# Splitting the chunk normalisation on the vector engine into four scheduled steps, with the norms stage moved later in the slot timeline

A Trainium2 kernel in raw Bass, reviewed for correctness before it was run.

## The reference

~~~python
import numpy as np
import jax
import jax.numpy as jnp
def _softmax(x, axis=-1):
    return jax.nn.softmax(x, axis=axis)
def _gelu(x):
    return jax.nn.gelu(x, approximate=True)
def _silu(x):
    return jax.nn.silu(x)
def _sigmoid(x):
    return jax.nn.sigmoid(x)
def _layernorm(x, axis=-1, eps=1e-05):
    m = jnp.mean(x, axis=axis, keepdims=True)
    v = jnp.var(x, axis=axis, keepdims=True)
    return (x - m) / jnp.sqrt(v + eps)
def _scatter_add(tgt, idx, src, axis=0):
    return tgt.at[idx].add(src)
def _segment_sum(src, seg, n):
    return jax.ops.segment_sum(src, seg, n)
kernel_name = 'mk_conv_attn_hybrid_d2_conv_nchw256_r4_55dfe7'
def setup_inputs(seed: int=0):
    np.random.seed(seed)
    _w = jnp.asarray
    def _rec_inputs():
        import jax
        import jax.numpy as jnp
        _gk = jax.random.key(seed)
        x = -0.0002091 + 1 * jax.random.normal(jax.random.fold_in(_gk, 1), (32, 64, 56, 56), jnp.float32)
        return x
    x = _rec_inputs()
    def _L0_conv_setup():
        import jax, jax.numpy as jnp
        import numpy as np
        key = jax.random.key(seed)
        k1, k2 = jax.random.split(key)
        x = jax.random.normal(k1, (32, 64, 56, 56), dtype=jnp.float32)
        fan_in = 64 * 3 * 3
        bound = 1.0 / np.sqrt(fan_in)
        weight = jax.random.uniform(k2, (64, 64, 3, 3), dtype=jnp.float32, minval=-bound, maxval=bound)
        return {'x': x, 'weight': weight}
    _L0_conv_all = _L0_conv_setup()
    _L0_conv_in = {k: v for k, v in _L0_conv_all.items() if k in ('weight',)}
    del _L0_conv_all
    def _L1_attn_setup():
        import jax, jax.numpy as jnp
        import numpy as np
        B, S, D, U = (8, 512, 64, 32)
        key = jax.random.key(seed)
        ks = jax.random.split(key, 5)
        inputs = jax.random.normal(ks[0], (B, S, D), dtype=jnp.float32)
        W_q = jax.random.normal(ks[1], (D, U), dtype=jnp.float32) * (1.0 / np.sqrt(D))
        W_k = jax.random.normal(ks[2], (D, U), dtype=jnp.float32) * (1.0 / np.sqrt(D))
        W_v = jax.random.normal(ks[3], (D, U), dtype=jnp.float32) * (1.0 / np.sqrt(D))
        W_o = jax.random.normal(ks[4], (U, D), dtype=jnp.float32) * (1.0 / np.sqrt(U))
        b_o = jnp.zeros((D,), dtype=jnp.float32)
        return {'inputs': inputs, 'W_q': W_q, 'W_k': W_k, 'W_v': W_v, 'W_o': W_o, 'b_o': b_o}
    _L1_attn_all = _L1_attn_setup()
    _L1_attn_in = {k: v for k, v in _L1_attn_all.items() if k in ('W_q', 'W_k', 'W_v', 'W_o', 'b_o')}
    del _L1_attn_all
    def _L1_ffn_setup():
        import jax, jax.numpy as jnp
        import numpy as np
        BN_EPS = 0.001
        def _bn(h, g, b, m, v):
            return g * (h - m) * jax.lax.rsqrt(v + BN_EPS) + b
        key = jax.random.key(seed)
        ks = jax.random.split(key, 8)
        B, F, Df = (64, 16, 64)
        E, H, D = (8, 64, 64)
        s1 = 1.0 / np.sqrt(Df)
        s2 = 1.0 / np.sqrt(H)
        return {'x': jax.random.normal(ks[0], (B, F, Df), jnp.float32), 'Wr': jax.random.normal(ks[1], (Df, E), jnp.float32) * s1, 'br': jnp.zeros((E,), jnp.float32), 'W1': jax.random.normal(ks[2], (E, Df, H), jnp.float32) * s1, 'b1': jnp.zeros((E, H), jnp.float32), 'g1': jnp.ones((E, H), jnp.float32), 'be1': jnp.zeros((E, H), jnp.float32), 'm1': jnp.zeros((E, H), jnp.float32), 'v1': jnp.ones((E, H), jnp.float32), 'W2': jax.random.normal(ks[3], (E, H, H), jnp.float32) * s2, 'b2': jnp.zeros((E, H), jnp.float32), 'g2': jnp.ones((E, H), jnp.float32), 'be2': jnp.zeros((E, H), jnp.float32), 'm2': jnp.zeros((E, H), jnp.float32), 'v2': jnp.ones((E, H), jnp.float32), 'Wo': jax.random.normal(ks[4], (E, H, D), jnp.float32) * s2, 'bo': jnp.zeros((E, D), jnp.float32)}
    _L1_ffn_all = _L1_ffn_setup()
    _L1_ffn_in = {k: v for k, v in _L1_ffn_all.items() if k in ('Wr', 'br', 'W1', 'b1', 'g1', 'be1', 'm1', 'v1', 'W2', 'b2', 'g2', 'be2', 'm2', 'v2', 'Wo', 'bo')}
    del _L1_ffn_all
    return {'x': x, 'L0_conv_weight': _L0_conv_in['weight'], 'L1_attn_W_q': _L1_attn_in['W_q'], 'L1_attn_W_k': _L1_attn_in['W_k'], 'L1_attn_W_v': _L1_attn_in['W_v'], 'L1_attn_W_o': _L1_attn_in['W_o'], 'L1_attn_b_o': _L1_attn_in['b_o'], 'L1_ffn_Wr': _L1_ffn_in['Wr'], 'L1_ffn_br': _L1_ffn_in['br'], 'L1_ffn_W1': _L1_ffn_in['W1'], 'L1_ffn_b1': _L1_ffn_in['b1'], 'L1_ffn_g1': _L1_ffn_in['g1'], 'L1_ffn_be1': _L1_ffn_in['be1'], 'L1_ffn_m1': _L1_ffn_in['m1'], 'L1_ffn_v1': _L1_ffn_in['v1'], 'L1_ffn_W2': _L1_ffn_in['W2'], 'L1_ffn_b2': _L1_ffn_in['b2'], 'L1_ffn_g2': _L1_ffn_in['g2'], 'L1_ffn_be2': _L1_ffn_in['be2'], 'L1_ffn_m2': _L1_ffn_in['m2'], 'L1_ffn_v2': _L1_ffn_in['v2'], 'L1_ffn_Wo': _L1_ffn_in['Wo'], 'L1_ffn_bo': _L1_ffn_in['bo']}
def reference(x, L0_conv_weight, L1_attn_W_q, L1_attn_W_k, L1_attn_W_v, L1_attn_W_o, L1_attn_b_o, L1_ffn_Wr, L1_ffn_br, L1_ffn_W1, L1_ffn_b1, L1_ffn_g1, L1_ffn_be1, L1_ffn_m1, L1_ffn_v1, L1_ffn_W2, L1_ffn_b2, L1_ffn_g2, L1_ffn_be2, L1_ffn_m2, L1_ffn_v2, L1_ffn_Wo, L1_ffn_bo):
    import jax
    import jax.numpy as jnp
    def _L0_conv_ref(x, weight):
        import jax, jax.numpy as jnp
        import numpy as np
        bw = jnp.sign(weight)
        out = jax.lax.conv_general_dilated(x, bw, window_strides=(1, 1), padding=((1, 1), (1, 1)), dimension_numbers=('NCHW', 'OIHW', 'NCHW'))
        return out
    def _L1_attn_ref(inputs, W_q, W_k, W_v, W_o, b_o):
        import jax, jax.numpy as jnp
        import numpy as np
        B, S, D, U = (8, 512, 64, 32)
        Q = jnp.einsum('bsd,du->bsu', inputs, W_q)
        K = jnp.einsum('bsd,du->bsu', inputs, W_k)
        V = jnp.einsum('bsd,du->bsu', inputs, W_v)
        scale = 1.0 / jnp.sqrt(jnp.asarray(U, dtype=inputs.dtype))
        attn = jnp.einsum('bqu,bku->bqk', Q, K) * scale
        w = jax.nn.softmax(attn, axis=-1)
        out = jnp.einsum('bqk,bku->bqu', w, V)
        return jnp.einsum('bsu,ud->bsd', out, W_o) + b_o + inputs
    def _L1_ffn_ref(x, Wr, br, W1, b1, g1, be1, m1, v1, W2, b2, g2, be2, m2, v2, Wo, bo):
        import jax, jax.numpy as jnp
        import numpy as np
        BN_EPS = 0.001
        def _bn(h, g, b, m, v):
            return g * (h - m) * jax.lax.rsqrt(v + BN_EPS) + b
        feat = jnp.mean(x, axis=0)
        w = jax.nn.softmax(feat @ Wr + br, axis=-1)
        h = jnp.einsum('bfd,edh->bfeh', x, W1) + b1
        h = jax.nn.relu(_bn(h, g1, be1, m1, v1))
        h = jnp.einsum('bfeh,ehk->bfek', h, W2) + b2
        h = jax.nn.relu(_bn(h, g2, be2, m2, v2))
        y = jnp.einsum('bfeh,ehd->bfed', h, Wo) + bo
        return jnp.einsum('bfed,fe->bfd', y, w)
    def _gn(v, G=32, eps=1e-05):
        B_, C_, H_, W_ = v.shape
        g = v.reshape(B_, G, C_ // G, H_, W_)
        m = jnp.mean(g, axis=(2, 3, 4), keepdims=True)
        s = jnp.var(g, axis=(2, 3, 4), keepdims=True)
        return ((g - m) / jnp.sqrt(s + eps)).reshape(v.shape)
    def _ln_c(v, eps=1e-06):
        m = jnp.mean(v, axis=1, keepdims=True)
        s = jnp.var(v, axis=1, keepdims=True)
        return (v - m) / jnp.sqrt(s + eps)
    def _ln_t(v, eps=1e-05):
        m = jnp.mean(v, axis=-1, keepdims=True)
        s = jnp.var(v, axis=-1, keepdims=True)
        return (v - m) / jnp.sqrt(s + eps)
    def _to_tokens(v):
        B_, C_, H_, W_ = v.shape
        return v.reshape(B_, C_, H_ * W_).transpose(0, 2, 1)
    def _from_tokens(t, like):
        B_, C_, H_, W_ = like.shape
        return t.transpose(0, 2, 1).reshape(B_, C_, H_, W_)
    x = x + _L0_conv_ref(_gn(x), L0_conv_weight)
    t = _to_tokens(x)
    t = t + _L1_attn_ref(_ln_t(t), L1_attn_W_q, L1_attn_W_k, L1_attn_W_v, L1_attn_W_o, L1_attn_b_o)
    t = t + _L1_ffn_ref(_ln_t(t), L1_ffn_Wr, L1_ffn_br, L1_ffn_W1, L1_ffn_b1, L1_ffn_g1, L1_ffn_be1, L1_ffn_m1, L1_ffn_v1, L1_ffn_W2, L1_ffn_b2, L1_ffn_g2, L1_ffn_be2, L1_ffn_m2, L1_ffn_v2, L1_ffn_Wo, L1_ffn_bo)
    x = _from_tokens(t, x)
    return x
_drawn_inputs = setup_inputs
def setup_inputs(seed=0):
    import zlib
    import numpy as np
    out = dict(_drawn_inputs(seed))
    spreads = {'L1_attn_b_o': (0.0, 0.8),
     'L1_ffn_br': (0.0, 0.8),
     'L1_ffn_b1': (0.0, 0.8),
     'L1_ffn_g1': (1.0, 0.6),
     'L1_ffn_be1': (0.0, 0.8),
     'L1_ffn_m1': (0.0, 0.8),
     'L1_ffn_v1': (1.0, 0.6),
     'L1_ffn_b2': (0.0, 2.0),
     'L1_ffn_g2': (1.0, 0.6),
     'L1_ffn_be2': (0.0, 2.0),
     'L1_ffn_m2': (0.0, 2.0),
     'L1_ffn_v2': (1.0, 0.6),
     'L1_ffn_bo': (0.0, 2.0)}
    factors = {'L1_attn_W_q': 8.0,
     'L1_attn_W_k': 8.0,
     'L1_attn_W_v': 8.0,
     'L1_attn_W_o': 8.0,
     'L1_ffn_Wr': 8.0,
     'L1_ffn_W1': 8.0,
     'L1_ffn_W2': 8.0,
     'L1_ffn_Wo': 7.396}
    for name, (base, spread) in spreads.items():
        noise = np.random.default_rng([zlib.crc32(name.encode()), seed]).standard_normal(out[name].shape)
        drawn = base * np.exp(spread * noise) if base else spread * noise
        out[name] = jnp.asarray(drawn.astype(out[name].dtype))
    for name, factor in factors.items():
        out[name] = (out[name] * factor).astype(out[name].dtype)
    return out
~~~

## The kernel before

This version passed the check below.

Parts that the change does not touch are left out, as marked.

~~~python
import numpy as np
import concourse.bass as bass
from concourse import mybir
from contextlib import ExitStack
F32, F32R = mybir.dt.float32, mybir.dt.float32r
ALU, ACT, AX = mybir.AluOpType, mybir.ActivationFunctionType, mybir.AxisListType
P = 128
C = 64
HW = 56
PAIRS = HW // 2
HALF = PAIRS * HW
S = 2 * HALF
U = 32
HID, EXP = 64, 8
EP = EXP // 2
CH = 4
CW = HALF // CH
CP = PAIRS // CH
QC = 8
QW = HALF // QC
KB = -(-S // P)
SP = KB * P
MC = 7
MW = S // MC
KS = 3 * U
MR = 4
NMR = -(-KB // MR)
AHEAD = 5
PADW = HW + 2
RB = -(-HALF // P)
RW = RB * P
SCALE = 1.0 / float(np.sqrt(U))
N_M0 = 4 * CH + AHEAD * MR * MC + AHEAD
N_M = 4 * CH + KB * MC + NMR
STEPS = KB + 1
SLOT = QC * STEPS
CONV_AT, NORMS_AT, STATS_AT = 3, 8, 85
def timeline(lag):
    order = []
    for c in range(QC):
        for k in range(0, KB, 2):
            order.append((c * STEPS + k, "attend", "score", (c, k)))
            if k + 1 < KB:
                order.append((c * STEPS + k + 1, "attend", "score", (c, k + 1)))
            order.append((c * STEPS + k + 3.1, "attend", "value", (c, k)))
        end, stage = ((c + 1) * STEPS, "attend") if c + 1 < QC else (0, "norms")
        order.append((end + 1.5, stage, "gather", (c,)))
        order.append((end + 4 + lag, stage, "project", (c,)))
    at = NORMS_AT
    for kind, q in (("mean", 0), ("mean", 1), ("var", 0), ("mean", 2), ("var", 1), ("mean", 3), ("var", 2), ("var", 3)):
        order.append((at + lag, "norms", kind, (q,)))
        if kind == "var":
            order.append((at + 5 + lag, "norms", "hi", (q,)))
        at += 2.5
    order += [(STATS_AT + 2.5 * m, "normalize", "stats", (m,)) for m in range(MC)]
    at = STATS_AT + 2.5 * MC
    order += [(at + 1, "normalize", "moments", ()), (at + 5 + lag, "normalize", "pair", ()), (at + 8 + lag, "normalize", "shift", ())]
    order += [(at + 12 + 4 * r + lag, "normalize", "pad", (r,)) for r in range(CH)]
    at = CONV_AT
    for kind, q in (("conv", 0), ("mean", 0), ("conv", 1), ("var", 0), ("mean", 1), ("conv", 2), ("var", 1), ("mean", 2),
                    ("conv", 3), ("var", 2), ("mean", 3), ("var", 3)):
        order.append((at + lag, "prepare", kind, (q,)))
        if kind == "var":
            order += [(at + 7 + 2 * n, "prepare", "proj", (q, n)) for n in range(4)]
        at += 3
    order += [(at + 5 + 3 * n + lag, "prepare", "values", (n,)) for n in range(2)]
    border = at + 12
    ahead = AHEAD * MR
    for b in range(KB):
        start, blocks, places, stage = (border, ahead, SLOT - 6 - border, "prepare") if b < ahead else (0.5, KB - ahead, border - 6, "attend")
        for m in range(MC):
            place = start + (b % ahead * MC + m) * places / (blocks * MC)
            order.append((place, stage, "max", (b, m)))
        if b % MR == MR - 1 or b == KB - 1:
            order.append((place + 1.3, stage, "blockmax", (b // MR,)))
            order.append((place + 2.6, stage, "negate", (b // MR,)))
            order.append((place + 4.2, stage, "row", (b // MR,)))
    return sorted(order, key=lambda entry: entry[0])
def rows_needed(c):
    return -(-(c + 1) * 2 * QW // (P * MR))
class Place:
    def __init__(self, slot, use, after):
        self.slot, self.use, self.after = slot, use, after
    def m(self, n):
        return n if self.slot is None else self.slot.count(N_M, N_M0 + n)
    def bank(self):
        return (self.use + (0 if self.slot is None else self.slot.c * N_M + N_M0)) % 2
class Image:
    def __init__(self, c, t=None):
        self.c, self.t, self.parity = c, t, c % 2
    def count(self, per, n):
        return self.c * per + n if self.t is None else self.t * (2 * per) + (self.c * per + n)
    def number(self):
        return self.c if self.t is None else self.t * 2 + self.c
def wait(engine, semaphore, value):
    if not isinstance(value, int) or value > 0:
        engine.wait_ge(semaphore, value)
def wait_apart(engine, semaphore, value, passed):
    wait(engine, semaphore, value)
    engine.sem_inc(passed, 1)
def walk(engine, images, lag, step):
    order = timeline(lag)
    def slot(normalize, prepare, attend, norms):
        stages = {"normalize": normalize, "prepare": prepare, "attend": attend, "norms": norms}
        uses, after = {}, {}
# ... lines 106 to 130 left out
def attention_phase(nc, images, x, conv_w, w_q, w_k, w_v, w_o, b_o, ident_in, block_in, pair_in, t2_dram, hi_dram, lo_dram, ident, feat):
# ... lines 132 to 134 left out
    with ctx:
        def sb(name, shape, dt=F32):
            return ctx.enter_context(nc.sbuf_tensor(name, shape, dt))
        def sem(name):
            return ctx.enter_context(nc.semaphore(name))
# ... lines 140 to 170 left out
        pb = [ctx.enter_context(nc.psum_tensor(f"bank{j}", [P, 512], F32)) for j in range(8)]
# ... lines 172 to 183 left out
        negmax_ready, row_done, row_ready = sem("negmax_ready"), sem("row_done"), sem("row_ready")
        s_done, p_ready, o_done, o_saved, proj_done, t2_ready = (sem(n) for n in ("s_done", "p_ready", "o_done", "o_saved", "proj_done", "t2_ready"))
        mean2_done, cent2_ready, sq2_ready, var2_done, rln2_ready, rstd2_ready, xn2_ready, feat_ready, hi_ready, lo_ready = (
            sem(n) for n in ("mean2_done", "cent2_ready", "sq2_ready", "var2_done", "rln2_ready", "rstd2_ready", "xn2_ready", "feat_ready", "hi_ready", "lo_ready"))
        t2_stored, hi_stored, lo_stored = sem("t2_stored"), sem("hi_stored"), sem("lo_stored")
        def proj_cols(tile, part, q, n):
            if n < 2:
                return tile[part, 0:S].rearrange("p (c a i) -> p c a i", a=2, i=QW)[:, q * CW // QW:(q + 1) * CW // QW, n, :]
            return tile[part, (n - 2) * HALF + q * CW:(n - 2) * HALF + (q + 1) * CW]
        def piece(tile, q):
            return tile[:, q * CW:(q + 1) * CW]
        with nc.Block() as block1:
            @block1.sync
            def _(sp):
                def load(dst, src):
                    sp.dma_start(dst, src).then_inc(loaded_w, 16)
                sp.dma_start(conv_raw[:], conv_w.rearrange("o i a b -> o i (a b)")).then_inc(conv_loaded, 16)
                load(ident[:], ident_in)
                load(block[:], block_in)
                load(pair[:], pair_in)
                for h in range(2):
                    rows = slice(h * C, (h + 1) * C)
                    for r in range(4):
                        load(wq_st[rows, r, :], w_q)
                        load(wk_st[rows, r, :], w_k)
                    load(wv_st[rows, :], w_v)
                    load(bo_col[rows, :], b_o.rearrange("(c a) -> c a", a=1))
                sp.wait_ge(fills_done, 1)
                load(wo_st[0:U, :], w_o)
                load(wo_st[C:C + U, :], w_o)
                def fetch(image):
                    n = image.number()
                    if image.c or image.t is not None:
                        sp.wait_ge(pad_hi, image.count(CH, 0))
                        sp.wait_ge(pad_lo, image.count(CH, 0))
                        sp.wait_ge(tres_ready, image.count(CH, 0))
                    src = x_flat[bass.ds(n, 1)].rearrange("i c n -> (i c) n")
                    for h in range(2):
                        sp.dma_start(xin[h * C:(h + 1) * C, :], src).then_inc(x_loaded, 16)
                    for h in range(2):
                        sp.dma_start(xpk[h * C:(h + 1) * C, :].rearrange("c (r w) -> c r w", w=HW),
                                     x_rows[bass.ds(n, 1), h].rearrange("i c r w -> (i c) r w")).then_inc(xpk_loaded, 16)
                def store(image):
                    n, par = image.number(), image.parity
                    def to(dram):
                        return dram[bass.ds(n, 1)].rearrange("i a c n -> (i a c) n")
                    sp.wait_ge(t2_ready, image.count(3 * QC, 3 * QC))
                    sp.dma_start(to(t2_dram), t2[:, par, :]).then_inc(t2_stored, 16)
                    sp.wait_ge(hi_ready, image.count(CH, CH))
                    sp.dma_start(to(hi_dram), hi[:].bitcast(F32)).then_inc(hi_stored, 16)
                    sp.wait_ge(lo_ready, image.count(CH, CH))
                    sp.dma_start(to(lo_dram), lo[:].bitcast(F32)).then_inc(lo_stored, 16)
                fetch(Image(0))
                fetch(Image(1))
                fetch(Image(2))
                store(Image(0))
                fetch(Image(3))
                store(Image(1))
                loops = (images - 4) // 2
                with sp.Fori(0, loops) as t:
                    for j in range(2):
                        fetch(Image(4 + j, t))
                        store(Image(2 + j, t))
                store(Image(images - 2))
                store(Image(images - 1))
                sp.wait_ge(t2_stored, 16 * images)
                sp.wait_ge(hi_stored, 16 * images)
                sp.wait_ge(lo_stored, 16 * images)
            @block1.gpsimd
            def _(gp):
# ... lines 254 to 268 left out
                gp.wait_ge(fills_done, 3)
                def step(stage, kind, im, place, *a):
                    if kind == "pad":
                        r, = a
                        rows = slice(r * HW // CH, (r + 1) * HW // CH)
                        cols = slice(r * S // CH, (r + 1) * S // CH)
                        wait_apart(gp, pad_hi, im.count(CH, r + 1), pool_passed)
                        gp.tensor_scalar(xin[:, cols], xin[:, cols], gs[:, 0:1], gb[:, 0:1], ALU.mult, ALU.add).then_inc(pool_chain, 1)
                        gp.wait_ge(pool_chain, im.count(CH, 1 + r))
                        inner = pad[C:P, 1 + rows.start:1 + rows.stop, 1:1 + HW]
                        gp.tensor_tensor(inner, xin[C:P, cols].rearrange("c (h w) -> c h w", w=HW), inner.bitcast(F32), ALU.subtract).then_inc(pad_lo, 1)
                        gp.wait_ge(pad_lo, im.count(CH, r + 1))
                    elif (stage, kind) == ("prepare", "var"):
                        q, = a
                        gp.wait_ge(rstd_ready, im.count(CH, q + 1))
                        gp.tensor_tensor(piece(xn, q), piece(xn, q), rstd[:, q % 2, :], ALU.mult).then_inc(xn_ready, 1)
                        gp.wait_ge(xn_ready, im.count(CH, q + 1))
                        gp.tensor_tensor(piece(base[:, im.parity, :], q), piece(tres, q), piece(xn, q), ALU.add).then_inc(base_ready, 1)
                    elif (stage, kind) == ("norms", "var"):
                        q, = a
                        gp.wait_ge(rstd2_ready, im.count(CH, q + 1))
                        gp.tensor_tensor(piece(xn2, q), piece(xn2, q), rstd2[:, q % 2, :], ALU.mult).then_inc(xn2_ready, 1)
                        gp.wait_ge(xn2_ready, im.count(CH, q + 1))
                        gp.tensor_tensor(piece(feat, q), piece(feat, q), piece(xn2, q), ALU.add).then_inc(feat_ready, 1)
                        gp.wait_ge(hi_ready, im.count(CH, q + 1))
                        if q == 0:
# ... lines 295 to 298 left out
            def _(dve):
# ... lines 300 to 322 left out
                def step(stage, kind, im, place, *a):
# ... lines 324 to 333 left out
                    elif kind == "negate":
                        r, = a
                        blocks = slice(r * MR, min((r + 1) * MR, KB))
                        dve.wait_ge(negmax_ready, im.count(2 * NMR, 2 * r + 1))
                        v.tensor_scalar(neg_max[:, KS + blocks.start:KS + blocks.stop], block_max[:, blocks], -1.0, None, ALU.mult).then_inc(negmax_ready, 1)
                    elif kind == "row":
                        r, = a
                        n0, n1 = r * MR * P, min((r + 1) * MR * P, S)
                        dve.wait_ge(m_done, place.m(place.use + 1))
                        v.tensor_copy(qs[par][KS:KS + 1, n0:n1], m_bank[place.bank()][KS:KS + 1, 0:n1 - n0]).then_inc(m_used, 1)
                    elif stage == "normalize":
                        if kind == "stats":
# ... lines 346 to 349 left out
                        elif kind == "moments":
# ... lines 351 to 353 left out
                            v.tensor_copy(mv2[:, 0:1], mv[:, 0:1])
                            v.scalar_tensor_tensor(mv2[:, 1:2], mv[:, 0:1], mv[:, 0:1], mv[:, 1:2], ALU.mult, ALU.add).then_inc(moments_ready, 1)
                        elif kind == "pair":
                            dve.wait_ge(pair_done, im.count(1, 1))
                            v.tensor_copy(gm[:], x0[:, 0:2]).then_inc(dve_chain, 1)
                            dve.wait_ge(dve_chain, im.count(MC + 4, 2 + MC + 2))
                            v.tensor_tensor(gsq[:, 0:1], gm[:, 0:1], gm[:, 0:1], ALU.mult).then_inc(dve_chain, 1)
                            dve.wait_ge(dve_chain, im.count(MC + 4, 2 + MC + 3))
                            v.tensor_tensor(gvar[:, 0:1], gm[:, 1:2], gsq[:, 0:1], ALU.subtract).then_inc(gvar_ready, 1)
                        elif kind == "shift":
                            dve.wait_ge(gs_ready, im.count(1, 1))
                            v.tensor_scalar(gsq[:, 1:2], gm[:, 0:1], -1.0, None, ALU.mult).then_inc(dve_chain, 1)
                            dve.wait_ge(dve_chain, im.count(MC + 4, 2 + MC + 4))
                            v.tensor_tensor(gb[:, 0:1], gsq[:, 1:2], gs[:, 0:1], ALU.mult).then_inc(gb_ready, 1)
                    elif stage == "prepare":
                        if kind == "conv":
                            q, = a
                            if q == 0:
                                dve.wait_ge(xpk_loaded, im.count(32, 32))
                            dve.wait_ge(conv_done, im.count(CH, q + 1))
                            v.tensor_tensor(piece(tres, q), x0[:, 0:CW], piece(xpk, q), ALU.add).then_inc(tres_ready, 1)
                        elif kind == "mean":
                            q, = a
                            dve.wait_ge(mean_done, im.count(CH, q + 1))
                            v.tensor_tensor(piece(xn, q), piece(tres, q), x0[:, 0:CW], ALU.subtract).then_inc(cent_ready, 1)
                        elif kind == "proj":
                            q, n = a
                            which = (qs, ks)[n // 2][par]
                            part = slice(U, 2 * U) if n < 2 else slice(2 * U, 3 * U)
                            dst, src = proj_cols(which, part, q, n), m_bank[place.bank()][part, 0:CW]
                            if n < 2:
                                src = src.rearrange("p (c i) -> p c i", i=QW)
                            dve.wait_ge(part_hi, im.count(4 * CH, 4 * q + n + 1))
                            v.tensor_tensor(dst, src, dst.bitcast(F32), ALU.subtract).then_inc(m_used, 1)
                    elif kind == "project":
                        c, = a
                        cols = slice(c * QW, (c + 1) * QW)
                        dve.wait_ge(proj_done, im.count(QC, c + 1))
                        if c == 0 and im.c:
                            wait(dve, t2_stored, im.count(16, -16))
                        v.reciprocal(rden[:], x1[:, QW:2 * QW]).then_inc(t2_ready, 1)
                        dve.wait_ge(t2_ready, im.count(3 * QC, 3 * c + 1))
                        v.tensor_tensor(onorm[:], x1[:, 0:QW], rden[:], ALU.mult).then_inc(t2_ready, 1)
                        dve.wait_ge(t2_ready, im.count(3 * QC, 3 * c + 2))
                        v.scalar_tensor_tensor(t2[:, par, cols], onorm[:], bo_col[:, 0:1], base[:, par, cols], ALU.add, ALU.add).then_inc(t2_ready, 1)
                    elif stage == "norms" and kind == "mean":
                        q, = a
                        if q == 0:
                            wait(dve, lo_ready, im.count(CH, 0))
                        dve.wait_ge(mean2_done, im.count(CH, q + 1))
                        v.tensor_tensor(piece(xn2, q), piece(t2[:, par, :], q), x1[:, 0:CW], ALU.subtract).then_inc(cent2_ready, 1)
                walk(dve, images, 0.0, step)
            @block1.scalar
            def _(act):
                s = nc.scalar
                act.preload_act_table_set("natural_log_exp_and_others")
                act.wait_ge(fills_done, 3)
                def step(stage, kind, im, place, *a):
                    par = im.parity
                    if stage == "normalize":
                        if kind == "pair":
                            act.wait_ge(gvar_ready, im.count(1, 1))
                            s.activation(gln[:, 0:1], gvar[:, 0:1], ACT.Ln, bias=eps5[:]).then_inc(gln_ready, 1)
                            act.wait_ge(gln_ready, im.count(1, 1))
                            s.activation(gs[:, 0:1], gln[:, 0:1], ACT.Exp, scale=-0.5).then_inc(gs_ready, 1)
                        elif kind == "pad":
                            r, = a
                            if r == 0:
                                act.wait_ge(gb_ready, im.count(1, 1))
                                wait(act, conv_done, im.count(CH, 0))
                            rows = slice(1 + r * HW // CH, 1 + (r + 1) * HW // CH)
                            cols = slice(r * S // CH, (r + 1) * S // CH)
                            s.activation(pad[:, rows, 1:1 + HW], xin[:, cols].rearrange("c (h w) -> c h w", w=HW), ACT.Identity,
                                         bias=gb[:, 0:1], scale=gs[:, 0:1]).then_inc(pad_hi, 1)
                    elif stage == "prepare":
                        if kind == "mean":
                            q, = a
# ... lines 431 to 438 left out
                        elif kind == "proj":
                            q, n = a
                            src = m_bank[place.bank()][0:KS, 0:CW]
                            if n < 2:
                                src = src.rearrange("p (c i) -> p c i", i=QW)
                            act.wait_ge(m_done, place.m(place.use + 1))
                            s.activation(proj_cols((qs, ks)[n // 2][par], slice(0, KS), q, n), src, ACT.Copy).then_inc(part_hi, 1)
                        elif kind == "values":
                            n, = a
                            act.wait_ge(v_done, im.count(2, n + 1))
                            b0, b1 = (0, 13) if n == 0 else (13, KB - 1)
                            last = s.activation(vs[par][:, b0:b1, 0:U], x0[:, 0:(b1 - b0) * U].rearrange("p (b u) -> p b u", u=U), ACT.Copy)
                            if n == 1:
                                last = s.activation(vs[par][0:S - b1 * P, b1, 0:U], x0[0:S - b1 * P, (b1 - b0) * U:(b1 - b0 + 1) * U], ACT.Copy)
                            last.then_inc(v_ready, 1)
                    elif kind == "score":
                        c, k = a
                        n = c * KB + k
                        act.wait_ge(s_done, im.count(QC * KB, n + 1))
                        s.activation(probs[:, n % 4, :], s_bank[n % 3][:, 0:2 * QW], ACT.Exp, scale=SCALE).then_inc(p_ready, 1)
                    elif kind == "gather":
                        c, = a
                        act.wait_ge(o_done, im.count(QC, c + 1))
                        s.activation(osb[:, c % 2, :], o_bank[:, 0:2 * QW], ACT.Copy).then_inc(o_saved, 1)
                    elif stage == "norms":
                        q, = a
                        if kind == "mean":
                            act.wait_ge(cent2_ready, im.count(CH, q + 1))
                            s.activation(sq2[:, q % 2, :], piece(xn2, q), ACT.Square).then_inc(sq2_ready, 1)
                        elif kind == "var":
                            act.wait_ge(var2_done, im.count(CH, q + 1))
                            s.activation(rstd2[:, q % 2, :], x1[:, 0:CW], ACT.Ln, bias=eps5[:]).then_inc(rln2_ready, 1)
                            act.wait_ge(rln2_ready, im.count(CH, q + 1))
                            s.activation(rstd2[:, q % 2, :], rstd2[:, q % 2, :], ACT.Exp, scale=-0.5).then_inc(rstd2_ready, 1)
                        elif kind == "hi":
                            act.wait_ge(xn2_ready, im.count(CH, q + 1))
                            if q == 0:
                                wait(act, hi_stored, im.count(16, 0))
                            s.activation(piece(hi, q), piece(xn2, q), ACT.Copy).then_inc(hi_ready, 1)
                walk(act, images, 2.2, step)
            @block1.tensor
            def _(pe):
                mm = nc.tensor.matmul
                pe.wait_ge(loaded_w, 16 * (3 + 2 * 10 + 2))
                pe.wait_ge(signs_ready, 1)
                for tap in range(9):
# ... lines 485 to 489 left out
                def step(stage, kind, im, place, *a):
                    par = im.parity
                    if kind == "max":
                        b, m = a
                        if (b, m) == (0, 0):
                            pe.wait_ge(m_used, place.m(place.use))
                        wait(pe, m_used, place.m(place.use - 1))
                        mm(m_bank[place.bank()][:, 0:MW], qs[par][0:KS, b * P:(b + 1) * P], ks[par][0:KS, m * MW:(m + 1) * MW], start=True, stop=True).then_inc(m_done, 1)
                    elif kind == "row":
                        r, = a
# ... lines 500 to 504 left out
                    elif kind == "score":
                        c, k = a
                        if k == 0:
                            wait(pe, m_used, place.m(place.after))
                        if k % 2 and k >= 3:
                            pe.wait_ge(p_ready, im.count(QC * KB, c * KB + k - 2))
                        mm(s_bank[(c * KB + k) % 3][:, 0:2 * QW], ks[par][0:KS + 1, k * P:(k + 1) * P], qs[par][0:KS + 1, c * 2 * QW:(c + 1) * 2 * QW],
                           start=True, stop=True).then_inc(s_done, 1)
                    elif kind == "value":
                        c, k = a
                        if k == 0:
                            wait(pe, o_saved, im.count(QC, c))
                        pe.wait_ge(p_ready, im.count(QC * KB, c * KB + min(k + 2, KB)))
                        for h in range(2):
                            half = slice(h * C, (h + 1) * C)
                            if k + 1 < KB:
                                mm(o_bank[half, 0:2 * QW], vs[par][:, k + h, :], probs[:, (c * KB + k + h) % 4, :], start=k == 0, stop=False)
                            else:
                                last = mm(o_bank[half, h * QW:(h + 1) * QW], vs[par][:, k, :], probs[:, (c * KB + k) % 4, h * QW:(h + 1) * QW], start=False, stop=True)
                        if k + 1 == KB:
                            last.then_inc(o_done, 1)
                    elif kind == "project":
                        c, = a
                        pe.wait_ge(o_saved, im.count(QC, c + 1))
                        if c == 0:
                            wait(pe, rln2_ready, im.count(CH, 0))
                        else:
                            pe.wait_ge(t2_ready, im.count(3 * QC, 3 * c - 1))
                        for n, weights in enumerate((wo_st, den_st)):
                            for h in range(2):
                                last = mm(x1[h * C:(h + 1) * C, n * QW:(n + 1) * QW], weights[:], osb[:, c % 2, h * QW:(h + 1) * QW], start=True, stop=True)
                        last.then_inc(proj_done, 1)
                    elif stage == "norms":
                        q, = a
                        if kind == "mean":
                            if q == 0:
                                pe.wait_ge(t2_ready, im.count(3 * QC, 3 * QC))
                            elif q == 1:
                                pe.wait_ge(cent2_ready, im.count(CH, 1))
                            else:
                                pe.wait_ge(rln2_ready, im.count(CH, q - 1))
                            mm(x1[:, 0:CW], block[:], piece(t2[:, par, :], q), start=True, stop=True).then_inc(mean2_done, 1)
                        elif kind == "var":
                            if q < 3:
                                pe.wait_ge(cent2_ready, im.count(CH, q + 2))
                            else:
                                pe.wait_ge(rln2_ready, im.count(CH, 3))
                            pe.wait_ge(sq2_ready, im.count(CH, q + 1))
                            mm(x1[:, 0:CW], block[:], sq2[:, q % 2, :], start=True, stop=True).then_inc(var2_done, 1)
                    elif kind == "pair":
                        pe.wait_ge(moments_ready, im.count(1, 1))
                        wait(pe, v_ready, im.count(2, 0))
                        mm(x0[:, 0:2], pair[:], mv2[:], start=True, stop=True).then_inc(pair_done, 1)
                    elif kind == "conv":
                        q, = a
                        pe.wait_ge(pad_lo, im.count(CH, min(q + 2, CH)))
                        if q == 0:
                            pe.wait_ge(gvar_ready, im.count(1, 1))
                        else:
                            pe.wait_ge(cent_ready, im.count(CH, q))
                        for r in range(4):
# ... lines 566 to 576 left out
                    elif kind == "var":
                        q, = a
                        if q < 3:
                            pe.wait_ge(tres_ready, im.count(CH, q + 2))
                        else:
                            pe.wait_ge(cent_ready, im.count(CH, CH))
                        pe.wait_ge(sq_ready, im.count(CH, q + 1))
# ... lines 584 to 612 left out
def expert_phase(nc, images, w_r, b_r, w1, b1, g1, be1, m1, v1, w2, b2, g2, be2, m2, v2, w3, b3, select_in,
# ... lines 614 to 617 left out
    with ctx:
        def sb(name, shape, dt=F32):
            return ctx.enter_context(nc.sbuf_tensor(name, shape, dt))
        def sem(name):
            return ctx.enter_context(nc.semaphore(name))
# ... lines 623 to 634 left out
        NB = 2 * RB
# ... lines 636 to 644 left out
        pb = [ctx.enter_context(nc.psum_tensor(f"ebank{j}", [P, 2, 512], F32)) for j in range(4)]
# ... lines 646 to 654 left out
        TURN_BANKS = -(-NB // 4)
        with nc.Block() as block2:
            @block2.sync
            def _(sp):
                def load(dst, src):
                    sp.dma_start(dst, src).then_inc(loaded, 16)
                load(select[:], select_in)
                for h in range(2):
# ... lines 663 to 665 left out
                    for name, src in (("b1", b1), ("g1", g1), ("be1", be1), ("m1", m1), ("v1", v1), ("b2", b2), ("g2", g2), ("be2", be2), ("m2", m2), ("v2", v2)):
                        sp.dma_start(cols[name][h * C:(h + 1) * C, :], src.rearrange("(e a) h -> a h e", a=2)[h], allow_slow_non_contiguous=True).then_inc(loaded, 16)
                load(b3f[:], b3)
                load(br_row[:], b_r.partition_broadcast(P))
                load(g2row[:], g2.rearrange("e k -> (e k)").partition_broadcast(P))
                load(v2row[:], v2.rearrange("e k -> (e k)").partition_broadcast(P))
                sp.wait_ge(filled, 1)
                for h in range(2):
                    load(w2f[h * C:(h + 1) * C, :, h * HID:(h + 1) * HID], rows_of(w2)[h])
            LOADS = 16 * (1 + 2 * 13 + 4 + 2)
# ... lines 676 to 696 left out
            def _(dve):
# ... lines 698 to 730 left out
                link(v.reciprocal(inverse[:], total[:]))
                v.tensor_tensor(gates[:], powers[:], inverse[:].rearrange("p (b e) -> p b e", e=1).broadcast_to([P, NB, EXP]), ALU.mult).then_inc(gates_ready, 1)
                for n in range(TURN_BANKS):
                    b1_, b0_ = min(4 * n + 4, NB), 4 * n
# ... lines 735 to 758 left out
        class Turn:
            def __init__(self, half, r, g=0):
                self.half, self.r, self.g = half, r, g
            def count(self, per, n):
# ... lines 763 to 774 left out
        with nc.Block() as block3:
            @block3.sync
            def _(sp):
                def body(turn):
                    for p in range(2):
                        sp.wait_ge(a_done, turn.count(2, p))
                        for j in (2 * p, 2 * p + 1):
                            sp.dma_start(xs[0:C, j, :].bitcast(F32), part(hi_dram, turn, j)).then_inc(xs_loaded, 16)
                            sp.dma_start(xs[C:P, j, :].bitcast(F32), part(lo_dram, turn, j)).then_inc(xs_loaded, 16)
                        sp.wait_ge(fin_ready, turn.count(2, p))
                        for h in range(2):
                            sp.dma_start(res[h * C:(h + 1) * C, p, :], part(t2_dram, turn, 2 * p + h)).then_inc(res_loaded, 16)
                turns(sp, None, body)
            @block3.gpsimd
            def _(gp):
                def body(turn):
                    for p in range(2):
                        gp.wait_ge(res_loaded, turn.count(64, 32 * (p + 1)))
                        if p == 0:
                            gp.wait_ge(gate_saved, turn.block_count(EP + 1, EP + 1))
                        gp.tensor_tensor(res[:, p, :], res[:, p, :], bias_w[:], ALU.add).then_inc(res_ready, 1)
                    for p in range(2):
                        gp.wait_ge(fin_ready, turn.count(2, p + 1))
# ... lines 798 to 803 left out
            def _(act):
                s = nc.scalar
                def prologue(turn):
                    act.wait_ge(fin_ready, turn.block_count(2 * groups, 0))
                    act.wait_ge(res_ready, turn.block_count(2 * groups, 0))
                    for e in range(EP + 1):
                        act.wait_ge(gate_done, turn.block_count(EP + 1, e + 1))
                        s.activation(gate_w[:, e, :] if e < EP else bias_w[:], bank4[:, e % 2, 0:CW], ACT.Copy).then_inc(gate_saved, 1)
                def body(turn):
                    for n in range(2 * EP):
# ... lines 814 to 818 left out
            def _(dve):
                v = nc.vector
                def body(turn):
                    for n in range(2 * EP):
# ... lines 823 to 826 left out
                        v.scalar_tensor_tensor(h2[:, n % 2, :, :], bank2[:, :, 0:CW], tmp["n2"][:, e:e + 1],
                                               gate_w[:, e:e + 1, :].broadcast_to([P, 2, CW]), ALU.max, ALU.mult).then_inc(h2_ready, 1)
                        if n == EP or n == 2 * EP - 1:
                            finish(turn, (n - 1) // EP if n == EP else 1)
                def finish(turn, p):
                    dve.wait_ge(c_done, turn.count(2, p + 1))
                    dve.wait_ge(res_ready, turn.count(2, p + 1))
                    if p == 0:
                        dve.wait_ge(stored, turn.count(64, 0))
                    v.tensor_tensor(fin[:, p, :], bank3[:, p, 0:CW], res[:, p, :], ALU.add).then_inc(fin_ready, 1)
                turns(dve, None, body)
            @block3.tensor
            def _(pe):
                mm = nc.tensor.matmul
                def prologue(turn):
                    for e in range(EP + 1):
                        wait_apart(pe, gate_saved, turn.block_count(EP + 1, max(e - 1, 0)), gate_passed)
                        weights = select[:, e, :] if e < EP else b3w[:].rearrange("e a c -> e (a c)")
                        mm(bank4[:, e % 2, 0:CW], weights, gates_t[:, bass.ds(turn.half * RW + turn.r * CW, CW)], start=True, stop=True).then_inc(gate_done, 1)
                def body(turn):
                    for n in range(2 * EP + 2):
# ... lines 848 to 877 left out
def build(nc, images, x, conv_w, w_q, w_k, w_v, w_o, b_o, w_r, b_r, w1, b1, g1, be1, m1, v1,
          w2, b2, g2, be2, m2, v2, w3, b3, ident_in, block_in, pair_in, select_in, out):
    t2_dram = nc.dram_tensor("t2_dram", (images, 2, C, HALF), F32).ap()
    hi_dram = nc.dram_tensor("hi_dram", (images, 2, C, HALF), F32).ap()
    lo_dram = nc.dram_tensor("lo_dram", (images, 2, C, HALF), F32).ap()
    with nc.sbuf_tensor("ident", [P, P], F32) as ident, nc.sbuf_tensor("feat", [P, RW], F32) as feat:
# ... lines 884 to 886 left out
INPUTS = ["x", "L0_conv_weight", "L1_attn_W_q", "L1_attn_W_k", "L1_attn_W_v", "L1_attn_W_o", "L1_attn_b_o", "L1_ffn_Wr", "L1_ffn_br",
# ... lines 888 to 897 left out
def kernel(**inputs):
# ... lines 899 to 902 left out
    for name, a in [(n, inputs[n]) for n in INPUTS] + list(constants().items()):
        a = np.ascontiguousarray(a)
        arrays[f"in_{name}_dram"] = a
        args.append(nc.dram_tensor(f"in_{name}_dram", a.shape, F32, kind="ExternalInput").ap())
    shape = tuple(inputs["x"].shape)
    out = nc.dram_tensor("out_dram", shape, F32, kind="ExternalOutput").ap()
# ... lines 909 to 912 left out
~~~

## The change

The softmax division after each attention chunk was one block of three chained vector-engine instructions inside the "project" step. The change keeps only the waits there and moves the arithmetic to a new "divide" step with four places on the timeline: two half-width reciprocals, the multiply, and the add of bias and residual. Other vector work can then fill the gaps between the dependent instructions. `t2_ready` now counts four per chunk, and `NORMS_AT` moves from 8 to 13 so that the second layer norm starts after the last chunk's final divide.

~~~diff
--- before.py
+++ after.py
@@ -33,9 +33,10 @@
 N_M0 = 4 * CH + AHEAD * MR * MC + AHEAD
 N_M = 4 * CH + KB * MC + NMR
 STEPS = KB + 1
 SLOT = QC * STEPS
-CONV_AT, NORMS_AT, STATS_AT = 3, 8, 85
+DVE_LAG = 0.0
+CONV_AT, NORMS_AT, STATS_AT = 3, 13, 85
 def timeline(lag):
     order = []
     for c in range(QC):
         for k in range(0, KB, 2):
@@ -45,8 +46,9 @@
             order.append((c * STEPS + k + 3.1, "attend", "value", (c, k)))
         end, stage = ((c + 1) * STEPS, "attend") if c + 1 < QC else (0, "norms")
         order.append((end + 1.5, stage, "gather", (c,)))
         order.append((end + 4 + lag, stage, "project", (c,)))
+        order += [(end + 5 + 1.4 * n + lag, stage, "divide", (c, n)) for n in range(4)]
     at = NORMS_AT
     for kind, q in (("mean", 0), ("mean", 1), ("var", 0), ("mean", 2), ("var", 1), ("mean", 3), ("var", 2), ("var", 3)):
         order.append((at + lag, "norms", kind, (q,)))
         if kind == "var":
@@ -226,9 +228,9 @@
                 def store(image):
                     n, par = image.number(), image.parity
                     def to(dram):
                         return dram[bass.ds(n, 1)].rearrange("i a c n -> (i a c) n")
-                    sp.wait_ge(t2_ready, image.count(3 * QC, 3 * QC))
+                    sp.wait_ge(t2_ready, image.count(4 * QC, 4 * QC))
                     sp.dma_start(to(t2_dram), t2[:, par, :]).then_inc(t2_stored, 16)
                     sp.wait_ge(hi_ready, image.count(CH, CH))
                     sp.dma_start(to(hi_dram), hi[:].bitcast(F32)).then_inc(hi_stored, 16)
                     sp.wait_ge(lo_ready, image.count(CH, CH))
@@ -386,24 +388,30 @@
                             dve.wait_ge(part_hi, im.count(4 * CH, 4 * q + n + 1))
                             v.tensor_tensor(dst, src, dst.bitcast(F32), ALU.subtract).then_inc(m_used, 1)
                     elif kind == "project":
                         c, = a
-                        cols = slice(c * QW, (c + 1) * QW)
                         dve.wait_ge(proj_done, im.count(QC, c + 1))
                         if c == 0 and im.c:
                             wait(dve, t2_stored, im.count(16, -16))
-                        v.reciprocal(rden[:], x1[:, QW:2 * QW]).then_inc(t2_ready, 1)
-                        dve.wait_ge(t2_ready, im.count(3 * QC, 3 * c + 1))
-                        v.tensor_tensor(onorm[:], x1[:, 0:QW], rden[:], ALU.mult).then_inc(t2_ready, 1)
-                        dve.wait_ge(t2_ready, im.count(3 * QC, 3 * c + 2))
-                        v.scalar_tensor_tensor(t2[:, par, cols], onorm[:], bo_col[:, 0:1], base[:, par, cols], ALU.add, ALU.add).then_inc(t2_ready, 1)
+                    elif kind == "divide":
+                        c, n = a
+                        cols = slice(c * QW, (c + 1) * QW)
+                        if n < 2:
+                            half = slice(n * QW // 2, (n + 1) * QW // 2)
+                            v.reciprocal(rden[:, half], x1[:, QW + half.start:QW + half.stop]).then_inc(t2_ready, 1)
+                            return
+                        dve.wait_ge(t2_ready, im.count(4 * QC, 4 * c + n))
+                        if n == 2:
+                            v.tensor_tensor(onorm[:], x1[:, 0:QW], rden[:], ALU.mult).then_inc(t2_ready, 1)
+                        else:
+                            v.scalar_tensor_tensor(t2[:, par, cols], onorm[:], bo_col[:, 0:1], base[:, par, cols], ALU.add, ALU.add).then_inc(t2_ready, 1)
                     elif stage == "norms" and kind == "mean":
                         q, = a
                         if q == 0:
                             wait(dve, lo_ready, im.count(CH, 0))
                         dve.wait_ge(mean2_done, im.count(CH, q + 1))
                         v.tensor_tensor(piece(xn2, q), piece(t2[:, par, :], q), x1[:, 0:CW], ALU.subtract).then_inc(cent2_ready, 1)
-                walk(dve, images, 0.0, step)
+                walk(dve, images, DVE_LAG, step)
             @block1.scalar
             def _(act):
                 s = nc.scalar
                 act.preload_act_table_set("natural_log_exp_and_others")
@@ -459,9 +467,9 @@
                     elif kind == "gather":
                         c, = a
                         act.wait_ge(o_done, im.count(QC, c + 1))
                         s.activation(osb[:, c % 2, :], o_bank[:, 0:2 * QW], ACT.Copy).then_inc(o_saved, 1)
-                    elif stage == "norms":
+                    elif stage == "norms" and kind != "divide":
                         q, = a
                         if kind == "mean":
                             act.wait_ge(cent2_ready, im.count(CH, q + 1))
                             s.activation(sq2[:, q % 2, :], piece(xn2, q), ACT.Square).then_inc(sq2_ready, 1)
@@ -528,18 +536,18 @@
                         pe.wait_ge(o_saved, im.count(QC, c + 1))
                         if c == 0:
                             wait(pe, rln2_ready, im.count(CH, 0))
                         else:
-                            pe.wait_ge(t2_ready, im.count(3 * QC, 3 * c - 1))
+                            pe.wait_ge(t2_ready, im.count(4 * QC, 4 * c - 1))
                         for n, weights in enumerate((wo_st, den_st)):
                             for h in range(2):
                                 last = mm(x1[h * C:(h + 1) * C, n * QW:(n + 1) * QW], weights[:], osb[:, c % 2, h * QW:(h + 1) * QW], start=True, stop=True)
                         last.then_inc(proj_done, 1)
-                    elif stage == "norms":
+                    elif stage == "norms" and kind != "divide":
                         q, = a
                         if kind == "mean":
                             if q == 0:
-                                pe.wait_ge(t2_ready, im.count(3 * QC, 3 * QC))
+                                pe.wait_ge(t2_ready, im.count(4 * QC, 4 * QC))
                             elif q == 1:
                                 pe.wait_ge(cent2_ready, im.count(CH, 1))
                             else:
                                 pe.wait_ge(rln2_ready, im.count(CH, q - 1))
~~~

## The check

The check is the build for the chip, then a run in the instruction-level simulator with its race detector on. The run must end, and the outputs must be finite and agree with the reference within bounds. The ways it can end:

A. it passes
B. a data race: two accesses to the same memory (SBUF, PSUM or DRAM) that nothing orders, a PSUM bank conflict among them
C. a semaphore race: a wait that different increments can meet, or an increment or clear that is not ordered with a wait and can change what the wait sees
D. deadlock or hang: instructions wait on each other for ever, whether the build finds the cycle, the simulator stops, or the run times out
E. NaN or inf turns up in an output or on the way
F. wrong values: finite, but they differ from the reference by more than the check allows
G. a read of memory that was never written or still holds another tile's data, or an access out of bounds
H. the build refuses the kernel: no space, an operand or instruction that the hardware rules do not allow, or a check of the builder such as low-precision accumulation
I. the chip stops the program with an error

## The review, before the run

**Counts of `t2_ready`.** Each chunk now makes four increments: two reciprocals, the multiply, and the add.
- The multiply waits for `4 * c + 2`, which covers both halves of `rden`. The add waits for `4 * c + 3`.
- PE's project waits for `4 * c - 1`, which is the multiply of chunk c-1, the last reader of `x1`.
- The store and PE's norms "mean" 0 wait for `4 * QC`. No `3 * QC` remains in the shown code. Only the vector engine increments this semaphore. Safe.

**Reuse of `rden`, `onorm` and `t2`.**
- Chunk c's reciprocals come after the vector engine itself waited for chunk c-1's multiply.
- Chunk c's multiply waits for `4 * c + 2`, which includes chunk c-1's add, the reader of `onorm`.
- The `t2_stored` wait stays in "project", ahead of every divide. Safe.

**Half-width slices.** QW is 196, so the halves are 0:98 and 98:196. The denominators are read at 196:294 and 294:392 of `x1`. Safe.

**Dispatch on other engines.** ACT and PE exclude "divide" from their `stage == "norms"` branches. In the attend stage no shown branch on PE, ACT or Pool matches it. The early `return` skips nothing. Safe.

**`base`.** Chunk 7's add runs in the next slot at place 9.2 and reads columns 1372 to 1567, in piece 3. Pool rewrites piece 3 of that parity only after the prepare "mean" 3 and "var" 3 chain, at places 33 and 36 before lag. Safe.

**Order on the timeline (least trusted).** `x1` is shared by the projections and by the norms "mean" and "var" matmuls. The norms loop places eight entries 2.5 apart starting at `NORMS_AT`:
- mean 0 at 13, mean 1 at 15.5, var 0 at 18, mean 2 at 20.5
- var 1 at 23, mean 3 at 25.5, var 2 at 28, var 3 at 30.5

`STEPS` is 26, so chunk 0's projection of the image being attended sits at `end + 4` = 26 + 4 = 30. Both entries add the same `lag` on PE, so whatever that lag is, `sorted` puts project 0 before var 3. With `NORMS_AT = 8`, var 3 stood at 25.5, safely before 30.

PE's project for c == 0 has `wait(pe, rln2_ready, im.count(CH, 0))` ahead of its matmuls. Chunk 7's project has stage "norms" and wraps to place 4 of the next slot. The norms image in a slot is therefore the one before the attended image. In the slot that attends image 1, this wait needs `rln2_ready` >= 4, meaning all four `Ln` activations of image 0's norms.

- ACT issues the fourth `Ln` after `act.wait_ge(var2_done, im.count(CH, q + 1))`, which for q = 3 needs `var2_done` >= 4.
- The fourth `var2_done` comes from PE's var 3, which now follows project 0 in PE's in-order stream.
- Vars 0, 1 and 2 (places 18, 23, 28) do complete, so `rln2_ready` stops at 3.
- PE waits for ACT, and ACT waits for a matmul queued behind PE's wait. The vector engine then sticks at project 0 on `proj_done`, and the sync engine's store of image 0 sticks on `hi_ready`.

No other engine increments either semaphore in the shown code, so nothing breaks the cycle. The Trainium skill's page on debugging hangs names an unsatisfiable set of semaphore waits as a kernel-level cause of a hang. The first slot escapes because image 0 has no norms stage beside it and its wait value is 0.

The wait also keeps project 0 from overwriting `x1` early, so the wrong order shows as a stop rather than as a race or wrong values. The left-out body of `walk` is one unseen part that bears on this order. It would have to reorder entries of the sorted list to escape.

Chances: A 3%, B 1%, C 1%, D 93%, E 0.5%, F 0.5%, G 0.5%, H 0.5%, I 0%.

Forecast: D

## The result

The version deadlocked.

~~~text
DeadlockException: Deadlock detected!
simulate(): machine quiescent with 25 timeline(s) still parked — deadlock:
  core 0 I-100: parked on SemWait { wait: SyncWait { sync_type: semaphore, id: 153, ant_name: Some("hi_ready"), wait_mode: sem_ge_imm, wait_value: Some(4), wait_reg: None }, receive_overhead_ns: 0 }
  core 0 I-11060: parked on DeviceAcquire { device: Engine { engine: PE, component: WAIT_STAGE }, role: OTHER, parts: DeviceParts { mask: 65535, mode: 0 } }
  core 0 I-11060: parked on SemWait { wait: SyncWait { sync_type: semaphore, id: 149, ant_name: Some("rln2_ready"), wait_mode: sem_ge_reg, wait_value: None, wait_reg: Some("PE_tmp_11032") }, receive_overhead_ns: 29 }
  core 0 I-11061: parked on DeviceAcquire { device: Engine { engine: PE, component: WAIT_STAGE }, role: OTHER, parts: DeviceParts { mask: 65535, mode: 0 } }
  core 0 I-11062: parked on DeviceAcquire { device: Engine { engine: PE, component: WAIT_STAGE }, role: OTHER, parts: DeviceParts { mask: 65535, mode: 0 } }
  core 0 I-11063: parked on DeviceAcquire { device: Engine { engine: PE, component: WAIT_STAGE }, role: OTHER, parts: DeviceParts { mask: 65535, mode: 0 } }
  core 0 I-11064: parked on DeviceAcquire { device: Engine { engine: PE, component: WAIT_STAGE }, role: OTHER, parts: DeviceParts { mask: 65535, mode: 0 } }
  core 0 I-11066: parked on DeviceAcquire { device: Engine { engine: PE, component: WAIT_STAGE }, role: OTHER, parts: DeviceParts { mask: 65535, mode: 0 } }
  core 0 I-1826: parked on SemWait { wait: SyncWait { sync_type: semaphore, id: 143, ant_name: Some("proj_done"), wait_mode: sem_ge_reg, wait_value: None, wait_reg: Some("DVE_tmp_1823") }, receive_overhead_ns: 11 }
  core 0 I-374: parked on SemWait { wait: SyncWait { sync_type: semaphore, id: 153, ant_name: Some("hi_ready"), wait_mode: sem_ge_reg, wait_value: None, wait_reg: Some("Pool_tmp_367") }, receive_overhead_ns: 35 }
  core 0 I-376: parked on DeviceAcquire { device: Engine { engine: Pool, component: WAIT_STAGE }, role: OTHER, parts: DeviceParts { mask: 65535, mode: 0 } }
  core 0 I-5686: parked on SemWait { wait: SyncWait { sync_type: semaphore, id: 139, ant_name: Some("s_done"), wait_mode: sem_ge_reg, wait_value: None, wait_reg: Some("Activation_tmp_5683") }, receive_overhead_ns: 8 }
  core 0 I-5688: parked on DeviceAcquire { device: Engine { engine: Activation, component: WAIT_STAGE }, role: OTHER, parts: DeviceParts { mask: 65535, mode: 0 } }
  Core 0: PE waits for ACT, ACT waits for PE.
  The program has branches, so an instruction said to be still to come may never run.
[cut]
~~~

## The repair

A later version passed the same check. Against the failing version:

~~~diff
--- before.py
+++ after.py
@@ -29,19 +29,19 @@
 PADW = HW + 2
 RB = -(-HALF // P)
 RW = RB * P
 SCALE = 1.0 / float(np.sqrt(U))
 N_M0 = 4 * CH + AHEAD * MR * MC + AHEAD
 N_M = 4 * CH + KB * MC + NMR
 STEPS = KB + 1
 SLOT = QC * STEPS
 DVE_LAG = 0.0
-CONV_AT, NORMS_AT, STATS_AT = 3, 13, 85
+CONV_AT, NORMS_AT, STATS_AT = 3, 10, 85
 def timeline(lag):
     order = []
     for c in range(QC):
         for k in range(0, KB, 2):
             order.append((c * STEPS + k, "attend", "score", (c, k)))
             if k + 1 < KB:
                 order.append((c * STEPS + k + 1, "attend", "score", (c, k + 1)))
             order.append((c * STEPS + k + 3.1, "attend", "value", (c, k)))
         end, stage = ((c + 1) * STEPS, "attend") if c + 1 < QC else (0, "norms")
~~~

## Why

**The lines.** The constant `CONV_AT, NORMS_AT, STATS_AT = 3, 13, 85` moves the norms stage of the previous image to a point where it overlaps project 0 of the attended image. `timeline` places the norms entries 2.5 apart, with var 2 at 28 and var 3 at 30.5. `STEPS` is 26, so chunk 0's project stands at `end + 4` = 30. On one engine both entries add the same `lag`, so PE's code order is var 2, project 0, var 3.

**The waits.** PE's project 0 has `wait(pe, rln2_ready, im.count(CH, 0))` ahead of its matmuls. For image 1 that asks for 4, which is all four `Ln` activations of image 0's norms. The fourth follows `act.wait_ge(var2_done, im.count(CH, q + 1))` with q = 3. Only PE's var 3 supplies that increment, and it stands later in PE's stream than the wait. PE therefore waits for ACT, and ACT needs a matmul behind PE's wait.

**Matching the message.**
- SP is parked on `hi_ready` with `wait_value: Some(4)`. That is the store of image 0, already past its `t2_ready` wait for `4 * QC`, so image 0's attention had ended and its norms had not.
- DVE is parked on `proj_done`. DVE's norms mean 3 stands at 25.5, ahead of project 0 at 30, so PE had issued mean 3. PE's later `rln2_ready` waits are in project 0 and then var 3. Had PE passed project 0, `proj_done` would have come. The parked I-11060 is therefore project 0.
- ACT is parked on `s_done`, ahead of its wait for the fourth `var2_done`. ACT's lag is 2.2, so its var 3 stands at 32.7, behind the chunk 1 scores at 30, 31 and 32. PE's matmul for one of those scores lies behind project 0 as well. The cycle is the same two engines: "PE waits for ACT, ACT waits for PE."
- Pool's wait on `hi_ready` follows from ACT having stopped.

**The repair.** Its only line sets `NORMS_AT` to 10. PE's var 3 moves to 27.5, ahead of project 0 at 30. ACT's var 3 moves to 29.7, ahead of the score at 30, so of the scores ACT needs those up to place 29 before the fourth `Ln`, and PE issues these ahead of project 0 unless its lag is negative. Both routes of the cycle are gone. This is a cure: the wait that protects `x1` is unchanged, and the order now lets it be met.

The old value 8 would not serve the new code (not run). Chunk 7's last divide wraps to place 9.2. DVE's norms mean 0 at 8 would wait for `mean2_done` ahead of it, and PE's mean 0 needs `t2_ready` at `4 * QC`, which that divide completes. Setting 10 lies between 9.2 and 12.5, the point where var 3 would reach 30.

The split into four divides, the recounting of `t2_ready`, the `kind != "divide"` guards and `DVE_LAG` are untouched by the repair.

**Not settled.** PE's lag and the register wait values are not printed. So it is open which score ACT stopped at, and whether `rln2_ready` stood at 2 or 3. Whether values between about 10.3 and 12.5 would also stop through `s_done` depends on that lag (not run).

## On a chip

The fault is in the program and not only in the checker: each engine runs its own stream, and no shown line other than ACT's `Ln` raises `rln2_ready`, so a chip would hang in the same place until the execute timeout. This rests on the code and on the Trainium skill's page on debugging hangs, which lists unsatisfiable semaphore waits as a cause; no chip run is shown.

## The review in hindsight

The review was right. The deciding step was to put numbers on both lists: "`sorted` puts project 0 before var 3", followed by reading the `c == 0` wait as needing the previous image's fourth `Ln`. The parked waits of DVE on `proj_done` and of the sync engine on `hi_ready` came out as it said.

One detail was not checked. It wrote that vars 0 to 2 "do complete, so `rln2_ready` stops at 3", and had ACT stand at `var2_done`. That ordered PE's stream but not ACT's. On ACT, lag 2.2 puts var 2 at 30.2 and var 3 at 32.7, while the chunk 1 scores, which carry no lag, stand at 30, 31 and 32. ACT can therefore stop at `s_done` first, as the message shows it did, and the count may have been 2. `walk(act, images, 2.2, step)` and the score entries in `timeline` show these places. The cycle and the letter do not change.

The detail matters for a repair, though. Moving var 3 just ahead of project 0 on PE need not be enough if ACT still meets a blocked score before its own var 3.

## What to carry to other kernels

When a constant shifts one stage of a static schedule, list the sorted order on each engine with that engine's lag, and check every cross-stage wait against it: the increment's producer must not stand behind the waiter in the same in-order stream. Follow the chain through the other engine too, since an unrelated earlier wait there, here a score on `s_done`, can close the cycle first. A stage that must fit between two neighbours has a lower and an upper bound, and meeting the first by a shift can break the second.
